# A change to a kernel

A Trainium2 kernel in raw Bass. Each change is traced through the code before it is run; then its result is given, and at the end why.

## The inputs

From the reference program:

~~~python
kernel_name = 'mk_seq_preln_d2_jaxref_r8_5db1d4'
~~~

The reference program's inputs, by name, type and shape:

~~~text
L0_attn_x: float32 [4, 512, 256]
L0_attn_Wq: float32 [256, 256]
L0_attn_bq: float32 [256]
L0_attn_Wkv: float32 [32, 256]
L0_attn_bkv: float32 [32]
L0_ffn_gate_w: float32 [2, 256]
L0_ffn_w_gate: float32 [2, 1024, 256]
L0_ffn_w_up: float32 [2, 1024, 256]
L0_ffn_w_down: float32 [2, 256, 1024]
L1_attn_W_xproj: float32 [48, 256]
L1_attn_W_dt: float32 [256, 32]
L1_attn_b_dt: float32 [256]
L1_attn_A_log: float32 [256, 8]
L1_attn_D_param: float32 [256]
L1_ffn_gate_w: float32 [64, 256]
L1_ffn_w_gate: float32 [64, 256, 176]
L1_ffn_w_up: float32 [64, 256, 176]
L1_ffn_w_down: float32 [64, 176, 256]
L1_ffn_sh_gate: float32 [352, 256]
L1_ffn_sh_up: float32 [352, 256]
L1_ffn_sh_down: float32 [256, 352]
~~~

## The kernel

This version passes the check below. Parts that the changes do not touch are left out, as marked.

~~~python
from contextlib import ExitStack
import concourse.bass as bass
from concourse import mybir
F32 = mybir.dt.float32
U32 = mybir.dt.uint32
I32 = mybir.dt.int32
ALU = mybir.AluOpType
ACT = mybir.ActivationFunctionType
AX = mybir.AxisListType.X
P = 128
B, L, D = 4, 512, 256
N = B * L
# ... lines 13 to 16 left out
FF = 1024
HALF = FF // 512
# ... lines 19 to 22 left out
CHAIN_AT = [0] + [TILE_AT[b] - S0 for b in range(1, B + 1)]
# ... lines 24 to 27 left out
GROUPS = K * NS // GROUP
PER_CHUNK = GROUPS // K
HS_RING = 3
E, CAP, TOPK, F1 = 64, 64, 6, 176
REST = F1 - P
PAIRS = E // 2
# ... lines 34 to 38 left out
FSH = 2 * F1
SH_ROWS = [128, 128, FSH - 256]
XW = D + E
PER_TOKEN = 4
SETS = PER_TOKEN // 2
EMPTY_STEP = CAP + PER_TOKEN
# ... lines 45 to 51 stand in the diff
ROOT = 9
LN = 3 * J + ROOT
AT_DIFF, AT = 5, 10
RT_SEL, RT_DIFF = J + 1, J + 2
RT_OPS = [J + 11, J + 17, J + 23, J + 27]
RT_AT = [sum(RT_OPS[0:b]) for b in range(B + 1)]
# ... lines 58 to 76 left out
def wait_from_one(eng, sem, count):
    if not isinstance(count, int) or count > 0:
        eng.wait_ge(sem, count)
def wait_apart(eng, passed, *waits):
    for sem, value in waits:
        wait_from_one(eng, sem, value)
    if any(not isinstance(v, int) for _, v in waits):
        eng.sem_inc(passed, 1)
def build(nc, x, wq_t, bq, wkv_t, bkv, gate0, wg0_t, wu0_t, wd0_t, wx_t, wdt_t, b_dt, a_log, d_par,
          gate1_t, wgu1, wd1, shg_t, shu_t, shd_t, out):
    with ExitStack() as ctx:
# ... lines 88 to 91 left out
        def sem(name):
            return ctx.enter_context(nc.semaphore(name))
        x_res = sb("x_res", [P, B * J, D])
        ident = sb("ident", [P, P])
        before_me = sb("before_me", [P, P])
        ones = sb("ones", [P, P])
        tok_local = sb("tok_local", [P, J])
        last_slot = sb("last_slot", [P, J])
        tok_value = sb("tok_value", [P, B * J])
# ... lines 101 to 103 left out
        slot_no = sb("slot_no", [E, CAP])
        sum_no = sb("sum_no", [P, PAIRS])
        zeros = sb("zeros", [P, XW])
# ... lines 107 to 111 left out
        big = sb("big", [P, 2 * K * 2 * FF + 2 * 8 * D])
        gu0 = big[:, 0:2 * K * 2 * FF].rearrange("p (e k g f) -> p e k g f", e=2, k=K, g=2)
        dn0 = big[:, 2 * K * 2 * FF:].rearrange("p (e c d) -> p e c d", e=2, c=8)
        front_sizes = dict(front_t=K * S0 * P, xn_f=J * D, xn_t=K * J * P, act_buf=4 * 512, mix=J * D, xs=S0 * D)
        front_area = sb("front_area", [P, sum(front_sizes.values())])
        in_front, start = {}, 0
        for name, size in front_sizes.items():
            in_front[name] = front_area[:, start:start + size]
            start += size
        pair_size = 4 * FSH + 3 * D
# ... lines 122 to 131 left out
        def pair_in(mem, at_gu, at_dn, mem_dn):
            gu1.append(mem[:, at_gu:at_gu + 4 * FSH].rearrange("p (a f) -> p a f", a=4))
            dn1.append((mem_dn[:, at_dn:at_dn + 2 * D], mem_dn[0:2 * REST, at_dn + 2 * D:at_dn + 3 * D]))
        def pairs_in(mem, count):
            for n in range(count):
                pair_in(mem, n * pair_size, n * pair_size + 4 * FSH, mem)
        pairs_in(big, AHEAD_IN_BIG)
        pairs_in(front_area, AHEAD_IN_FRONT)
        pair_in(big, AHEAD_IN_BIG * pair_size, AHEAD_IN_FRONT * pair_size, front_area)
        pairs_in(scan_area, AHEAD_IN_SCAN)
        pair_in(front_weights, 0, AHEAD_IN_SCAN * pair_size, scan_area)
# ... lines 143 to 148 left out
        w_g1 = sb("w_g1", [P, K, E])
        column_sums = sb("column_sums", [P, E])
# ... lines 151 to 169 left out
        slot_idx = sb("slot_idx", [P, B, J], U32)
        slot_w = sb("slot_w", [P, B, J])
        xs_end = front_sizes["front_t"] + 2 * J * D
        xs = [mem.rearrange("p (s d) -> p s d", s=S0) for mem in (in_front["xs"], front_area[:, xs_end - S0 * D:xs_end])]
# ... lines 174 to 191 left out
        sc = sb("sc", [P, J, E])
        sc66 = sb("sc66", [P, J, E + 2])
        sc_s = sb("sc_s", [P, 3, J])
        top = sb("top", [P, J, 8])
        marked = sb("marked", [P, J, E + 2])
        placed = att_s[:].rearrange("p r n -> p (r n)")[:, 0:J * E]
# ... lines 198 to 203 left out
        idx_get, idx_put = (att_s[:].rearrange("p r n -> p (r n)")[:, n:n + PAIRS].bitcast(U32)
                            for n in (J * E, J * E + PAIRS))
        area = bc[:].rearrange("p n l -> p (n l)")
        at = [0]
        def carve(n):
            at[0] += n
            return area[:, at[0] - n:at[0]]
        ids_t = carve(E)
        xg = [carve(XW) for _ in range(ROW_RING)]
        xg_t = carve(2 * K * P).rearrange("p (s k t) -> p s k t", s=2, k=K)
        sig1 = carve(2 * F1).rearrange("p (s f) -> p s f", s=2)
        h1 = carve(2 * (F1 + REST)).rearrange("p (s f) -> p s f", s=2)
        h1_t = carve(4 * P).rearrange("p (s c t) -> p s c t", s=2, c=2)
        pairs_in(carve(pair_size), 1)
# ... lines 218 to 225 stand in the diff
        ssm_ps = ps("ssm_ps")
# ... lines 227 to 238 stand in the diff
        w_attn_loaded = sem("w_attn_loaded")
        w_ffn_loaded = sem("w_ffn_loaded")
        w_ssm_loaded = sem("w_ssm_loaded")
        w_tail_loaded = sem("w_tail_loaded")
        pool_consts = sem("pool_consts")
# ... lines 244 to 298 left out
        gu1_filled = sem("gu1_filled")
        tanh1_ready = sem("tanh1_ready")
        silu1_steps = sem("silu1_steps")
        h1_ready = sem("h1_ready")
        gaps_clear = sem("gaps_clear")
        h1_turned = sem("h1_turned")
# ... lines 305 to 310 stand in the diff
        part_steps = sem("part_steps")
        out_ready = sem("out_ready")
        passed = {e: sem(f"passed_{e}") for e in ("sp", "pool", "pe", "dve")}
        plan = """
            ffn_load.0.0 attn_in.0.0 awake.0.0 attn_turn.0.0 awake.0.1 attn_in.1.0 attn_qkv.0.0 attn_qkv.0.1 attn_in.2.0
            attn_qkv.0.2 awake.0.2 awake.0.3 awake.0.4 attn_qkv.0.3 attn_score.0.0 attn_turn.1.0 awake.0.5 attn_qkv.1.0
# ... lines 317 to 351 left out
        def stage_of(name, batch, part="0"):
            return name, int(batch), int(part)
# ... lines 354 to 374 left out
        def run_pairs(part):
            for p in range(PAIRS):
                part(p)
        block = ctx.enter_context(nc.Block())
        @block.sync
        def _(sp):
# ... lines 381 to 384 left out
            sp.dma_start(x_res[:, 0:J, :], xv[:, 0:J, :]).then_inc(x_loaded[0], 16)
# ... lines 386 to 391 left out
            for b in range(1, B):
                sp.dma_start(x_res[:, b * J:(b + 1) * J, :], xv[:, b * J:(b + 1) * J, :]).then_inc(x_loaded[b], 16)
# ... lines 394 to 415 left out
            def ffn_out(b, _):
                wait_from_one(sp, yt_loaded, b * 16 * J)
                rows = ysorted_dram[b > 0].rearrange("(s p) d -> p s d", p=P)
                at = CHAIN_AT[b]
                if b:
                    sp.wait_ge(ysorted_clear, 16)
                for first, last in ((0, TILES_OF[b] - 1), (TILES_OF[b] - 1, TILES_OF[b])):
                    sp.wait_ge(y_copied, TILE_AT[b] + last)
                    sp.dma_start(rows[:, at + first:at + last, :], xs[b % 2][:, first:last, :]).then_inc(ys_stored, 16)
# ... lines 425 to 433 left out
            def places(b, _):
                wait_apart(sp, passed["sp"], (scores_copied, b + 1))
                sp.dma_start(table[0:N, :].rearrange("(b j p) d -> p b j d", b=B, p=P)[:, b, :, :],
                             xf[:]).then_inc(table_stored, 16)
            def ssm_exp(b, _):
                for j in range(J):
                    sp.dma_start(part_of[b * J + j].rearrange("p (r d) -> p r d", r=PER_TOKEN),
                                 zeros[:, 0:D].unsqueeze(1).broadcast_to([P, PER_TOKEN, D])).then_inc(parts_clear, 16)
            def weights(p):
# ... lines 443 to 456 left out
                else:
                    sp.wait_ge(down1_filled, p - RING + 1)
# ... lines 459 to 469 left out
            sp.wait_ge(pool_consts, 13)
            run(sp, dict(ffn_load=ffn_load, ffn_out=ffn_out, ssm_proj=ssm_proj, ssm_exp=ssm_exp, places=places,
                         weights_ahead=weights_ahead, weights_more=weights_more),
                [(misc, MISCS, ("ssm_proj",))])
            for p in range(RING - 1, PAIRS):
# ... lines 475 to 481 stand in the diff
        def _(pool):
            nc.gpsimd.memset(zeros[:], 0.0).then_inc(pool_consts, 1)
            nc.gpsimd.memset(ones[:], 1.0).then_inc(pool_consts, 1)
            nc.gpsimd.memset(ident[:], 0.0).then_inc(pool_consts, 1)
            pool.wait_ge(pool_consts, 3)
            nc.gpsimd.affine_select(out=ident[:], in_=ident[:], compare_op=ALU.not_equal, fill=1.0, base=0,
                                    pattern=[[-1, P]], channel_multiplier=1).then_inc(pool_consts, 1)
            nc.gpsimd.affine_select(out=before_me[:], in_=ones[:], compare_op=ALU.is_gt, fill=0.0, base=0,
                                    pattern=[[1, P]], channel_multiplier=-1).then_inc(pool_consts, 1)
            for dst, pattern, base, mult in ((tok_local[:], [[P, J]], 0, 1),
                                             (last_slot[:], [[-P, J]], SLOTS - 1, -1),
                                             (tok_value[:], [[-PER_TOKEN * L, B], [-PER_TOKEN * P, J]],
                                              PER_TOKEN * N, -PER_TOKEN),
# ... lines 495 to 498 left out
                                             (sum_no[:], [[0, PAIRS // SETS], [2, SETS]], 0, 0)):
                nc.gpsimd.iota(dst, pattern, base=base, channel_multiplier=mult,
# ... lines 501 to 503 left out
            for i, rows in enumerate(sorted_dram):
                into = rows.rearrange("(s p) d -> p s d", p=P)
                pool.dma_start(into, zeros[:, 0:D].unsqueeze(1).broadcast_to(into.shape)).then_inc(sorted_clear[i], 16)
            into = ysorted_dram[1].rearrange("(s p) d -> p s d", p=P)[:, S0:, :]
            pool.dma_start(into, zeros[:, 0:D].unsqueeze(1).broadcast_to(into.shape)).then_inc(ysorted_clear, 16)
            empty_rows = table[N:TABLE_ROWS, :].rearrange("(a p) d -> p a d", p=P)
            pool.dma_start(empty_rows, zeros[:].unsqueeze(1).broadcast_to(empty_rows.shape)
                           ).then_inc(scratch_clear, 16)
            def route_slots(b, _):
                wait_apart(pool, passed["pool"], (ln_steps[1], (b + 1) * LN), (route_steps, RT_AT[b + 1]))
                pool.wait_ge(sorted_clear[b > 0], 16)
                for j in range(J):
                    pool.indirect_dma_start(sorted_dram[b > 0], bass.IndirectOffsetOnAxis(slot_idx[:, b, j:j + 1], 0),
                                            xn_f[:, j, :], None).then_inc(rows_sorted, 16)
            def ffn_out(b, _):
                wait_apart(pool, passed["pool"], (ys_stored, (b + 1) * 32))
                for j in range(J):
                    pool.indirect_dma_start(xs[b % 2][:, j, :], None, ysorted_dram[b > 0],
                                            bass.IndirectOffsetOnAxis(slot_idx[:, b, j:j + 1], 0)).then_inc(yt_loaded, 16)
            def gates(b, _):
                wait_apart(pool, passed["pool"], (gate_steps, (b + 1) * GT), (ln_steps[3], (b + 1) * LN))
                nc.gpsimd.tensor_copy(xf[:, :, D:XW], sc66[:, :, 0:E]).then_inc(scores_copied, 1)
            def fetch(p):
                pool.indirect_dma_start(xg[p % ROW_RING], None, table,
                                        bass.IndirectOffsetOnAxis(idx_get[:, p:p + 1], 0)
                                        ).then_inc(xg_loaded[p % ROW_RING], 16)
            def tables(b, _):
# ... lines 531 to 533 left out
                pool.wait_ge(parts_clear, 16 * TILES)
                for p in range(ROW_RING):
                    fetch(p)
            run(pool, dict(route_slots=route_slots, ffn_out=ffn_out, gates=gates, tables=tables))
            for p in range(PAIRS):
                pool.wait_ge(yo_halves, 2 * (p + 1))
                if p + ROW_RING < PAIRS:
                    fetch(p + ROW_RING)
                if p >= SETS:
# ... lines 543 to 548 stand in the diff
            expert_of, gu_use, h_use = {}, {}, {}
            def transposes(blocks, *ready):
                slot, use = turn.next()
                wait_apart(pe, passed["pe"], (turn_moved, use - 1), *ready)
                for col, rows, width, src in blocks:
                    mm = pe.transpose(turn_ps[slot][0:width, col:col + rows], src, ident[0:rows, 0:rows])
# ... lines 555 to 565 left out
            def awake(b, _):
# ... lines 567 to 570 left out
                for _ in range(2):
                    pe.matmul(ssm_ps[:, 0:D], ident[:], zeros[:, 0:D], start=True, stop=True)
# ... lines 573 to 576 left out
            def attn_qkv(b, j):
# ... lines 578 to 581 left out
                for k in range(K):
                    mm = pe.matmul(turn_ps[slot][:, 0:QKV], xn_attn_t[:, k, j, :], w_qkv[:, k, :],
                                   start=(k == 0), stop=(k == K - 1))
                mm.then_inc(turn_filled, 1)
            def route_slots(b, _):
# ... lines 587 to 589 left out
                pe.matmul(misc_ps[:, 0:J], before_me[:], rt[:, 6, 0:J], start=True, stop=True)
                pe.matmul(misc_ps[:, J:2 * J], ones[:], rt[:, 6, 0:J], start=True, stop=True).then_inc(misc_filled, 1)
# ... lines 592 to 599 left out
            def ffn(b, s):
                j, half = s // HALF, s % HALF
# ... lines 602 to 604 left out
                for g, bank in ((0, gate_ps[slot]), (1, up_ps[slot])):
                    for k in range(K):
                        mm = pe.matmul(bank[:], xs_t[:, k, j, :],
                                       gu0[:, expert_of[b, j], k, g, half * 512:(half + 1) * 512],
# ... lines 609 to 614 left out
            def ffn_down(b, j):
# ... lines 616 to 618 left out
                for half in range(HALF):
                    for c in range(4):
                        mm = pe.matmul(misc_ps[:, 0:D], h0_t[:, half, c * P:(c + 1) * P],
                                       dn0[:, expert_of[b, j], half * 4 + c, :],
                                       start=(half == 0 and c == 0), stop=(half == HALF - 1 and c == 3))
# ... lines 624 to 627 left out
            def ssm_proj(b, _):
                _, use = misc.next()
                pe.wait_ge(misc_moved, use)
                for k in range(K):
                    mm = pe.matmul(misc_ps[0:R + 2 * NS, :], w_x[:, k, :], y_fm[:, k, :],
                                   start=(k == 0), stop=(k == K - 1))
                mm.then_inc(misc_filled, 1)
                for c in range(K):
                    _, use = misc.next()
                    pe.wait_ge(misc_moved, use)
                    pe.matmul(misc_ps[:], w_dt[:, c * P:(c + 1) * P], x_dbl[0:R, :], start=True, stop=True
                              ).then_inc(misc_filled, 1)
            def ssm_sum(b, g):
# ... lines 641 to 650 left out
                for n in range(GROUP):
                    last = g % PER_CHUNK == PER_CHUNK - 1 and n == GROUP - 1
                    for j in range(J):
                        mm = pe.matmul(ssm_ps[:, tokens[j]], hs[:, g % HS_RING, n, tokens[j]], ident[:],
                                       is_transpose=True, start=False, stop=last, skip_group_check=True)
                mm.then_inc(group_summed, 1)
            def gates_in(b, _):
                pe.wait_ge(w_tail_loaded, 16 * 5)
                if b == B - 1:
                    turn_tiles(x_res[:, b * J:(b + 1) * J, :], J, after_ssm=b)
# ... lines 661 to 664 left out
            def gates(b, _):
                _, use = misc.next()
                pe.wait_ge(misc_moved, use)
                for j in range(J):
                    for k in range(K):
                        turned = back_t if b == B - 1 else gate_t[b]
                        mm = pe.matmul(misc_ps[:, j * E:(j + 1) * E], turned[:, k, j, :], w_g1[:, k, :],
                                       start=(k == 0), stop=(k == K - 1))
                if b == 0:
                    for k in range(K):
                        mm = pe.matmul(misc_ps[:, J * E:(J + 1) * E], ones[:], w_g1[:, k, :],
                                       start=(k == 0), stop=(k == K - 1))
                mm.then_inc(misc_filled, 1)
            def places(b, _):
                transposes([(q * P, P, P, placed[:, q * P:(q + 1) * P]) for q in range(2)], (top_steps, (b + 1) * TOP))
            def shared_mm(b, m):
# ... lines 681 to 683 left out
                for g, bank in ((0, gate_ps[slot]), (1, up_ps[slot])):
# ... lines 685 to 692 left out
            def shared_out(b, h):
# ... lines 694 to 696 left out
                shared_down(misc_ps, h).then_inc(misc_filled, 1)
            def shared_down(bank, h):
                for jj in range(2):
                    for m, rows in enumerate(SH_ROWS):
# ... lines 701 to 711 left out
            def turn_rows(p):
# ... lines 713 to 715 left out
                for k in range(K):
                    mm = pe.transpose(turn_ps[0][:, k * P:(k + 1) * P], xg[slot][:, k * P:(k + 1) * P], ident[:])
# ... lines 718 to 728 left out
            def turn_h1(p):
# ... lines 730 to 734 left out
                pe.transpose(turn_ps[1][:, 0:P], mine[:, 2 * REST:], ident[:])
                pe.transpose(turn_ps[1][0:2 * REST, P:2 * P], mine[:, 0:2 * REST], ident[:]).then_inc(h1_turned, 1)
            def down1(p):
# ... lines 738 to 745 left out
                mm.then_inc(down1_filled, 1)
            def pair(p):
                gate_up1(p)
                if p + 1 < PAIRS:
                    turn_rows(p + 1)
                if p >= 1:
# ... lines 752 to 757 stand in the diff
            turn_h1(PAIRS - 1)
            down1(PAIRS - 2)
# ... lines 760 to 768 stand in the diff
                                   start=(k == 0), stop=(k == PER_TOKEN - 1))
                mm.then_inc(parts_summed, 1)
        @block.scalar
        def _(act):
            act.preload_act_table_set("exp_and_others")
            turn, misc, gu, _ = rings()
            def move_turned(out_ap, of_bank):
                slot, use = turn.next()
                act.wait_ge(turn_filled, use + 1)
                nc.scalar.copy(out_ap, of_bank(turn_ps[slot])).then_inc(turn_moved, 1)
# ... lines 779 to 785 left out
            def attn_qkv(b, j):
# ... lines 787 to 789 left out
                nc.scalar.copy(qkv[:, j, :], turn_ps[slot][:, 0:QKV]).then_inc(turn_moved, 1)
# ... lines 791 to 809 left out
            def ffn_down(b, j):
                _, use = misc.next()
                act.wait_ge(misc_filled, use + 1)
                nc.scalar.copy(xs[b % 2][:, j, :], misc_ps[:, 0:D]).then_inc(misc_moved, 1)
# ... lines 814 to 822 left out
            def ssm_proj(b, _):
# ... lines 824 to 826 left out
                nc.scalar.copy(x_dbl[:], misc_ps[0:R + 2 * NS, :]).then_inc(misc_moved, 1)
                wait_from_one(act, dbu_ready, b * GROUPS)
                for c in range(K):
                    _, use = misc.next()
                    act.wait_ge(misc_filled, use + 1)
                    nc.scalar.activation(sp_z[:, c, :], misc_ps[:], ACT.Identity, bias=bdt_col[:, c:c + 1]
# ... lines 833 to 844 left out
            def ssm_delta(b, _):
                act.wait_ge(dve_consts, 6)
                for i, square in enumerate((soft_s0, soft_s1)):
# ... lines 848 to 880 left out
            def tables(b, _):
                move_turned(ids_t, lambda bank: bank[:, 0:E])
# ... lines 883 to 887 left out
            def move_rows(p):
                act.wait_ge(xg_turned, p + 1)
                nc.scalar.copy(xg_t[:, p % 2, :, :], turn_ps[0][:, 0:K * P].rearrange("p (k t) -> p k t", k=K)
                               ).then_inc(xgt_ready, 1)
            def move_h1(p):
                act.wait_ge(h1_turned, p + 1)
                nc.scalar.copy(h1_t[:, p % 2, :, :], turn_ps[1][:, 0:2 * P].rearrange("p (c t) -> p c t", c=2)
                               ).then_inc(h1t_ready, 1)
            def pair(p):
                act.wait_ge(gu1_filled, p + 1)
                wait_from_one(act, h1_ready, 3 * (p - 1))
                nc.scalar.activation(sig1[:, p % 2, :], gate_ps[p % 2][:, 0:F1], ACT.Tanh, scale=0.5
                                     ).then_inc(tanh1_ready, 1)
                if p + 1 < PAIRS:
                    move_rows(p + 1)
                if p >= 1:
                    move_h1(p - 1)
# ... lines 905 to 911 stand in the diff
        def _(dve):
            turn, misc, gu, silu_ring = rings()
            tt, ts, stt = nc.vector.tensor_tensor, nc.vector.tensor_scalar, nc.vector.scalar_tensor_tensor
            reduce, recip = nc.vector.tensor_reduce, nc.vector.reciprocal
            def wide(ap, n):
                return ap.unsqueeze(2).broadcast_to([P, ap.shape[1], n])
            def norm(n, b, dst):
                s, w, mv = ln_steps[n], ln_w[n], ln_mv[n]
                for j in range(J):
                    nc.vector.bn_stats(ln_st[n][:, j, :], x_res[:, b * J + j, :]).then_inc(s, 1)
# ... lines 922 to 925 left out
                ts(w[:, 0, :], mv[:, :, 1], EPS, None, ALU.add).then_inc(s, 1)
# ... lines 927 to 929 left out
                ts(r.bitcast(I32), v.bitcast(I32), -0.5, float(HALF_EXPONENT), ALU.mult, ALU.add).then_inc(s, 1)
                dve.wait_ge(s, root + 2)
                tt(t, r, r, ALU.mult).then_inc(s, 1)
                dve.wait_ge(s, root + 3)
                tt(t, t, v, ALU.mult).then_inc(s, 1)
                dve.wait_ge(s, root + 4)
                stt(out=t, in0=t, scalar=-10.0 / 3.0, in1=t, op0=ALU.add, op1=ALU.mult).then_inc(s, 1)
                dve.wait_ge(s, root + 5)
                stt(out=r, in0=t, scalar=5.0, in1=r, op0=ALU.add, op1=ALU.mult).then_inc(s, 1)
                dve.wait_ge(s, root + 6)
                tt(t, r, r, ALU.mult).then_inc(s, 1)
                dve.wait_ge(s, root + 7)
                stt(out=t, in0=t, scalar=-0.5 / CUBE ** 3, in1=v, op0=ALU.mult, op1=ALU.mult).then_inc(s, 1)
                dve.wait_ge(s, root + 8)
                stt(out=r, in0=t, scalar=1.5 / CUBE, in1=r, op0=ALU.add, op1=ALU.mult).then_inc(s, 1)
# ... lines 945 to 948 left out
            def apply_norm(n, b, dst, j):
                ts(dst[:, j, 0:D], x_res[:, b * J + j, :], ln_mv[n][:, j, 0:1], ln_w[n][:, 2, j:j + 1],
# ... lines 951 to 958 left out
            def attn_score(b, _):
# ... lines 960 to 964 left out
                tt(qkv, qkv, b_qkv[:].unsqueeze(1).broadcast_to([P, J, QKV]), ALU.add).then_inc(attn_steps, 1)
                dve.wait_ge(attn_steps, b * AT + 1)
                tt(w4, q4, k4, ALU.mult).then_inc(attn_steps, 1)
                dve.wait_ge(attn_steps, b * AT + 2)
                reduce(score, mix.rearrange("p j (h d) -> p (j h) d", h=H), AX, ALU.add).then_inc(attn_steps, 1)
                dve.wait_ge(attn_steps, b * AT + 3)
                reduce(best, score.unsqueeze(2), AX, ALU.max).then_inc(attn_steps, 1)
                dve.wait_ge(attn_steps, b * AT + 4)
                tt(diff, score, best, ALU.subtract).then_inc(attn_steps, 1)
            def attn_add(b, _):
                v4 = qkv[:, :, D + HD:QKV].unsqueeze(2).broadcast_to([P, J, H, HD])
                dve.wait_ge(attn_exp, b + 1)
                reduce(den, ex.unsqueeze(2), AX, ALU.add).then_inc(attn_steps, 1)
# ... lines 978 to 980 left out
                tt(prob, ex, rec, ALU.mult).then_inc(attn_steps, 1)
                dve.wait_ge(attn_steps, b * AT + 8)
                tt(w4, v4, prob.rearrange("p (j h) -> p j h", j=J).unsqueeze(3).broadcast_to([P, J, H, HD]),
                   ALU.mult).then_inc(attn_steps, 1)
                dve.wait_ge(attn_steps, b * AT + 9)
                xb = x_res[:, bass.ds(b * J, J), :]
                tt(xb, xb, mix, ALU.add).then_inc(attn_steps, 1)
                wait_apart(dve, passed["dve"], (attn_steps, (b + 1) * AT))
            def route_gate(b, _):
# ... lines 990 to 993 left out
                if b == 0:
                    dve.wait_ge(w_attn_loaded, 16 * 3)
                    tt(g0_row[:, 1, :], g0_row[:, 1, :], g0_row[:, 0, :], ALU.subtract).then_inc(gap_ready, 1)
# ... lines 997 to 1003 left out
                ts(rt[:, 6, 0:J], gap, 0.0, None, ALU.is_gt).then_inc(s, 1)
                stt(out=rt[:, 2, 0:J], in0=gap, scalar=-1.0, in1=gap, op0=ALU.mult, op1=ALU.min).then_inc(s, 1)
            def route_slots(b, _):
                s = route_steps
                dve.wait_ge(route_exp, b + 1)
                ts(rt[:, 4, 0:J], rt[:, 3, 0:J], 1.0, None, ALU.add).then_inc(s, 1)
# ... lines 1010 to 1013 left out
                nc.vector.tensor_copy(rt[:, 7, :], misc_ps[:, 0:2 * J]).then_inc(misc_moved, 1)
                dve.wait_ge(misc_moved, use + 1)
                nc.vector.tensor_tensor_scan(rt[:, 8, 0:J], ones[:, 0:J], rt[:, 7, J:2 * J], 0.0,
                                             ALU.mult, ALU.add).then_inc(s, 1)
                tt(rt[:, 9, 0:J], rt[:, 7, 0:J], rt[:, 7, J:2 * J], ALU.subtract).then_inc(s, 1)
# ... lines 1019 to 1021 left out
                tt(rt[:, 10, 0:J], rt[:, 6, 0:J], last_slot[:], ALU.mult).then_inc(s, 1)
                dve.wait_ge(s, RT_AT[b] + J + 7)
                tt(rt[:, 11, 0:J], rt[:, 9, 0:J], rt[:, 8, 0:J], ALU.add).then_inc(s, 1)
                dve.wait_ge(s, RT_AT[b] + J + 8)
                tt(rt[:, 12, 0:J], tok_local[:], rt[:, 11, 0:J], ALU.subtract).then_inc(s, 1)
                dve.wait_ge(s, RT_AT[b] + J + 9)
                tt(slot_idx[:, b, :], rt[:, 12, 0:J], rt[:, 10, 0:J], ALU.add).then_inc(s, 1)
                ts(rt_ex[:, b, :], tile_thr[:], rt[0:1, 8, J - 1:J], None, ALU.is_le).then_inc(s, 1)
            def chain_rows(b):
                s, n = route_steps, RT_AT[b] + J + 6
                count, edge0, edge1, tiles0, tiles1 = (rt_sums[:, row, :] for row in range(5))
                def col(of, g):
                    return of[:, g:g + 1]
                rank0, rank1, part = rt[:, 12, 0:J], rt[:, 11, 0:J], rt[:, 5, 0:J]
                before = col(count, b - 1) if b > 1 else 0.0
                dve.wait_ge(s, n)
                stt(out=rank1, in0=rt[:, 9, 0:J], scalar=before, in1=rt[:, 8, 0:J], op0=ALU.add, op1=ALU.add).then_inc(s, 1)
                ts(col(count, b), rt[:, 8, J - 1:J], before, None, ALU.add).then_inc(s, 1)
                dve.wait_ge(s, n + 2)
                below = rt_tiles[:, 0:J * b]
                ts(below, counts_down[:, J * (B - 1 - b):J * (B - 1)], col(count, b), float(P), ALU.is_gt, ALU.mult
                   ).then_inc(s, 1)
                stt(out=rank0, in0=tok_local[:], scalar=float(L * (b - 1)), in1=rank1, op0=ALU.add, op1=ALU.subtract
                    ).then_inc(s, 1)
                dve.wait_ge(s, n + 3)
                reduce(col(edge0, b), below, AX, ALU.add).then_inc(s, 1)
                dve.wait_ge(s, n + 5)
                ts(col(edge1, b), col(edge0, b), -1.0, float(CHAIN_AT[b + 1] * P), ALU.mult, ALU.add).then_inc(s, 1)
                n += 6
                dve.wait_ge(s, n)
                if b > 1:
                    for row in (0, 1):
                        tt(col((tiles0, tiles1)[row], b), col((edge0, edge1)[row], b), col((edge0, edge1)[row], b - 1),
# ... lines 1055 to 1058 left out
                ts(rt_ex[:, b, :], tile_at[:], first0[0:1, b:b + 1], None, ALU.is_ge).then_inc(s, 1)
                row1 = rt[:, 1, 0:J]
                ts(row1, rank1, col(edge0, 1), None, ALU.add).then_inc(s, 1)
                n += 2
                row0 = rank0
                for g in range(1, b):
                    dve.wait_ge(s, n)
                    ts(part, rank1, col(edge1, g), col(tiles0, g + 1), ALU.is_ge, ALU.mult).then_inc(s, 1)
                    dve.wait_ge(s, n + 1)
                    tt(row1, row1, part, ALU.add).then_inc(s, 1)
                    n += 2
                for g in range(1, b):
                    added = rt[:, 5, J:2 * J] if g == 1 else rt[:, 1, J:2 * J]
                    ts(added, rank0, col(edge0, g), col(edge1 if g == 1 else tiles1, g), ALU.is_ge, ALU.mult).then_inc(s, 1)
                n += b - 1
                for g in range(1, b):
                    added = rt[:, 5, J:2 * J] if g == 1 else rt[:, 1, J:2 * J]
                    dve.wait_ge(s, n)
                    tt(row0, row0, added, ALU.add).then_inc(s, 1)
                    n += 1
                dve.wait_ge(s, n)
                tt(row1, row1, row0, ALU.subtract).then_inc(s, 1)
                dve.wait_ge(s, n + 1)
                tt(row1, row1, rt[:, 6, 0:J], ALU.mult).then_inc(s, 1)
                dve.wait_ge(s, n + 2)
                tt(slot_idx[:, b, :], row0, row1, ALU.add).then_inc(s, 1)
# ... lines 1085 to 1098 left out
            def ffn_out(b, _):
                dve.wait_ge(yt_loaded, (b + 1) * 16 * J)
                for j in range(J):
                    xt = x_res[:, b * J + j, :]
# ... lines 1103 to 1108 left out
            def ssm_proj(b, _):
                if b == 0:
                    dve.wait_ge(a_ready, 1)
                    for c in range(K):
                        ts(d_diag[:, c, :], ident[:], d_col[:, c:c + 1], None, ALU.mult).then_inc(diag_ready, 1)
                    ts(a_col[:], a_col[:], -1.0, None, ALU.mult).then_inc(a_ready, 1)
            def ssm_delta(b, _):
                s, done = z_steps, b * ZS
                dve.wait_ge(sp_funcs, b * SF + 3)
                stt(out=delta, in0=soft_t, scalar=1.0, in1=delta, op0=ALU.add, op1=ALU.mult).then_inc(s, 1)
                dve.wait_ge(sp_funcs, b * SF + 4)
                stt(out=soft_t, in0=soft_t, scalar=3.0, in1=sp_e, op0=ALU.add, op1=ALU.mult).then_inc(s, 1)
# ... lines 1121 to 1126 left out
                stt(out=delta, in0=sp_z, scalar=0.0, in1=soft_t, op0=ALU.max, op1=ALU.add).then_inc(s, 1)
            def ssm(b, g):
                c, n0 = g // PER_CHUNK, g % PER_CHUNK * GROUP
                flat = "p n l -> p (n l)"
                buf, at = hs[:, g % HS_RING, :, :], b * GROUPS + g
                if g == 0:
                    dve.wait_ge(bc_loaded, (b + 1) * 16)
                if n0 == 0:
                    dve.wait_ge(z_steps, (b + 1) * ZS)
                    tt(sp_z[:, c, :], delta[:, c, :], y_fm[:, c, :], ALU.mult).then_inc(du_ready, 1)
                    dve.wait_ge(du_ready, b * K + c + 1)
                wait_from_one(dve, group_summed, at - HS_RING + 1)
                tt(buf, sp_z[:, c, :].unsqueeze(1).broadcast_to([P, GROUP, L]), bc[:, n0:n0 + GROUP, :], ALU.mult
                   ).then_inc(dbu_ready, 1)
                dve.wait_ge(da_ready, at * GROUP + GROUP)
                dve.wait_ge(dbu_ready, at + 1)
                nc.vector.tensor_tensor_scan(buf.rearrange(flat), d_a[:, g % 2, :, :].rearrange(flat),
                                             buf.rearrange(flat), 0.0, ALU.mult, ALU.add).then_inc(scanned, 1)
                dve.wait_ge(scanned, at + 1)
                tt(buf, buf, bc[:, NS + n0:NS + n0 + GROUP, :], ALU.mult).then_inc(hc_ready, 1)
            def ssm_add(b, c):
                dve.wait_ge(group_summed, b * GROUPS + (c + 1) * PER_CHUNK)
                xb = x_res[:, b * J:(b + 1) * J, c * P:(c + 1) * P]
                tt(xb, xb, ssm_ps[:].rearrange("p (j d) -> p j d", j=J), ALU.add).then_inc(x_after_ssm, 1)
# ... lines 1151 to 1155 left out
            def gates(b, _):
# ... lines 1157 to 1159 left out
                lg = misc_ps[:, 0:J * E].rearrange("p (j e) -> p j e", j=J)
# ... lines 1161 to 1163 left out
                if b == 0:
                    nc.vector.tensor_copy(column_sums[:], misc_ps[:, J * E:(J + 1) * E]).then_inc(raw_steps, 1)
                    dve.wait_ge(raw_steps, 1)
                reduce(sc_s[:, 0, :], lg, AX, ALU.max).then_inc(s, 1)
                dve.wait_ge(s, b * GT + 1)
                tt(sc[:], lg, wide(sc_s[:, 0, :], E), ALU.subtract).then_inc(misc_moved, 1)
                dve.wait_ge(gate_exp, b + 1)
                shares(b)
            def scores_of_raw(b, lg):
                s, below = gate_steps, att_s[:].rearrange("p r n -> p (r n)")[:, 0:J * E].rearrange("p (j e) -> p j e", j=J)
                for j in range(J):
                    stt(out=below[:, j, :], in0=column_sums[:], scalar=ln_mv[3][:, j, 0:1], in1=lg[:, j, :],
# ... lines 1176 to 1178 left out
                reduce(sc_s[:, 0, :], below, AX, ALU.min).then_inc(s, 1)
                dve.wait_ge(s, b * GT + 1)
                tt(sc[:], wide(sc_s[:, 0, :], E), below, ALU.subtract).then_inc(raw_steps, 1)
# ... lines 1182 to 1185 left out
            def shares(b):
                s = gate_steps
                reduce(sc_s[:, 1, :], sc[:], AX, ALU.add).then_inc(s, 1)
# ... lines 1189 to 1192 left out
                tt(sc66[:, :, 0:E], sc[:], wide(sc_s[:, 2, :], E), ALU.mult).then_inc(s, 1)
                wait_apart(dve, passed["dve"], (s, (b + 1) * GT))
            def places(b, _):
# ... lines 1196 to 1208 left out
                by_half = placed.rearrange("p (q h e) -> p h q e", q=2, h=2)
                for h in range(2):
                    at = b * J + 2 * h
                    stt(out=by_half[:, h, :, :], in0=marked[:, 2 * h:2 * h + 2, 0:E], scalar=-3.0,
                        in1=wide(tok_value[:, at:at + 2], E), op0=ALU.is_equal, op1=ALU.mult).then_inc(s, 1)
            values_turned = {}
            def rounds(b, m):
# ... lines 1216 to 1225 left out
                if last == ROUNDS:
                    nc.vector.tensor_copy(later, keep[CAP:P, ::-1]).then_inc(s, 1)
                    dve.wait_ge(s, b * RD + 2 * ROUNDS + 1)
                    tt(held, keep[0:CAP, :], later, ALU.max).then_inc(s, 1)
# ... lines 1230 to 1232 left out
            def shared_out(b, h):
                _, use = misc.next()
                dve.wait_ge(misc_filled, use + 1)
                xb = x_res[:, bass.ds(b * J + 2 * h, 2), :]
                tt(xb, xb, misc_ps[:].rearrange("p (j d) -> p j d", j=2), ALU.add).then_inc(misc_moved, 1)
            nc.vector.memset(d_a, 0.0).then_inc(dve_consts, 1)
            nc.vector.memset(work[:], 0.0).then_inc(dve_consts, 1)
            nc.vector.memset(sc66[:, :, E:E + 1], -1.0).then_inc(dve_consts, 1)
            nc.vector.memset(sc66[:, :, E + 1:E + 2], -2.0).then_inc(dve_consts, 1)
            for i in range(2):
                nc.vector.memset(soft_col[:, i:i + 1], SOFT_SHIFT[i]).then_inc(dve_consts, 1)
            def tables(b, _):
                stt(out=ids_z, in0=held, scalar=0.0, in1=slot_no[:], op0=ALU.is_equal, op1=ALU.mult
                    ).then_inc(ids_steps, 1)
                dve.wait_ge(ids_steps, 1)
                for half in range(2):
                    stt(out=ids[:, half, :], in0=ids_z, scalar=float(PER_TOKEN * N), in1=held, op0=ALU.add, op1=ALU.subtract
# ... lines 1250 to 1252 left out
                by_pair = ids_t.rearrange("p (n e) -> p n e", e=2)
                for e in range(2):
                    rows = slice(e * CAP, (e + 1) * CAP)
                    stt(out=idx_put[rows, :], in0=by_pair[rows, :, e], scalar=float(e), in1=sum_no[rows, :],
                        op0=ALU.add, op1=ALU.add).then_inc(ids_steps, 1)
                dve.wait_ge(ids_steps, 5)
                ts(idx_get.bitcast(I32), idx_put.bitcast(I32), float(PER_TOKEN * TABLE_ROWS - 1), None, ALU.min
                   ).then_inc(ids_steps, 1)
                dve.wait_ge(ids_steps, 6)
                ts(idx_get, idx_get, 2, None, ALU.logical_shift_right).then_inc(ids_steps, 1)
# ... lines 1263 to 1271 left out
            def weigh(p):
                par, slot, at_yo = p % 2, p % ROW_RING, p % YO_RING
                dve.wait_ge(down1_filled, p + 1)
                wait_from_one(dve, rows_put[at_yo], 16 * (p // YO_RING))
                for e in range(2):
                    rows = slice(e * CAP, (e + 1) * CAP)
                    col = D + e + 2 * p
                    ts(yo[rows, at_yo, :], y_ps[par][rows, 0:D], xg[slot][rows, col:col + 1], None,
                       ALU.mult).then_inc(yo_halves, 1)
            def pair(p):
# ... lines 1282 to 1284 left out
                stt(out=s, in0=s, scalar=1.0, in1=gate_ps[par][:, 0:F1], op0=ALU.add, op1=ALU.mult
                    ).then_inc(silu1_steps, 1)
                dve.wait_ge(silu1_steps, p + 1)
                for rows, first, last, to in ((slice(0, P), REST, F1, 2 * REST), (slice(0, CAP), 0, REST, REST),
                                              (slice(CAP, P), 0, REST, 0)):
                    stt(out=h1[rows, par, to:to + last - first], in0=sig1[rows, par, first:last], scalar=0.5,
# ... lines 1291 to 1296 stand in the diff
            for h in range(2):
                dve.wait_ge(last_filled, h + 1)
                xb = x_res[:, bass.ds((B - 1) * J + 2 * h, 2), :]
# ... lines 1300 to 1314 stand in the diff
    import concourse.bacc as bacc
    from concourse.bass_utils import run_bass_kernel_spmd
    def arr(name, *axes):
        a = np.asarray(inputs[name])
        return np.ascontiguousarray(a.transpose(axes) if axes else a)
    down = arr("L1_ffn_w_down").reshape(PAIRS, 2, F1, D)
    arrays = {
        "x": arr("L0_attn_x").reshape(N, D),
# ... lines 1323 to 1330 left out
        "wgu1": np.ascontiguousarray(np.concatenate(
            [arr(name).reshape(PAIRS, 2 * K, P, F1) for name in ("L1_ffn_w_gate", "L1_ffn_w_up")],
            axis=3)),
        "wd1": np.ascontiguousarray(np.concatenate(
            [np.concatenate([down[:, 0, REST:], down[:, 1, REST:]], axis=2).reshape(PAIRS, -1),
             np.concatenate([down[:, 1, 0:REST], down[:, 0, 0:REST]], axis=1).reshape(PAIRS, -1)], axis=1)),
# ... lines 1337 to 1342 left out
    args.append(nc.dram_tensor("out_rows", (N, D), F32, kind="ExternalOutput").ap())
# ... lines 1344 to 1346 left out
~~~

## The check

Each version is built for the chip and then run in the instruction-level simulator with its race detector on. The run must end, and the outputs must be finite and agree with the reference within bounds. A version can fail by a data race, a semaphore race, a deadlock, NaN or inf, wrong values, a read of memory that it has not written, or a refusal by the build. The simulator fills memory that was never written with NaN and refuses most reads of bytes that still belong to an earlier tile.

## Change 1, to the kernel above

~~~diff
--- before.py
+++ after.py
@@ -45,7 +45,13 @@
 TABLE_ROWS = N + P
 PART_ROWS = PER_TOKEN * N + E * EMPTY_STEP
 YO_RING = 4
+WAKE_LAST = 14
 TILES = B * J
+LATE = TILES // 2
+BY_PE = [*range(LATE, TILES), LATE - 1]
+BY_DVE = [*range(LATE - 1)]
+OUT_ORDER = [i for two in zip(BY_DVE, BY_PE) for i in two] + BY_PE[len(BY_DVE):]
+CLEAR_FROM = PAIRS - LATE - 1
 EPS = 1e-5
 HALF_EXPONENT = 0x5F3759DF
 CUBE = 8.0 / 3.0
@@ -218,8 +224,12 @@
         pairs_in(row_area, 1)
         yo = carve(YO_RING * D).rearrange("p (s d) -> p s d", s=YO_RING)
         part_size = PER_TOKEN * D
-        parts = [mem[:, n * part_size:(n + 1) * part_size] for mem, count in ((big, 8), (front_area, 5), (area, 3))
-                 for n in range(count)]
+        parts = [mem[:, at:at + part_size]
+                 for mem, base, count in ((big, 0, 4), (front_area, 2 * part_size, 4),
+                                          (big, 2 * pair_size, 6), (front_area, 0, 2))
+                 for at in range(base, base + count * part_size, part_size)]
+        reached, reach, late = placed[:, 0:E], placed[:, E:E + 3], placed[:, E + 8:E + 8 + LATE]
+        late_idx = placed[:, E + 16:E + 16 + LATE].bitcast(U32)
         gate_ps = [ps("gate_ps0"), ps("gate_ps1")]
         up_ps = [ps("up_ps0"), ps("up_ps1")]
         turn_ps = [ps("turn_ps0"), ps("turn_ps1")]
@@ -227,12 +237,13 @@
         misc_ps = ps("misc_ps")
         y_ps = [ssm_ps, misc_ps]
         banks = (*gate_ps, *up_ps, *turn_ps, ssm_ps, misc_ps)
-        sum_ps = {i: banks[i // 2][:, 0:D] for i in range(0, TILES, 2)}
+        sum_ps = {i: banks[n % 8][:, n // 8 * D:(n // 8 + 1) * D] for n, i in enumerate(BY_PE)}
         sorted_dram = [nc.dram_tensor(f"sorted_dram{i}", (rows, D), F32).ap() for i, rows in enumerate((SLOTS, CHAIN))]
         ysorted_dram = [nc.dram_tensor(f"ysorted_dram{i}", (rows, D), F32).ap() for i, rows in enumerate((SLOTS, CHAIN))]
         bc_dram = nc.dram_tensor("bc_dram", (2 * NS, L), F32).ap()
         table = nc.dram_tensor("table", (TABLE_ROWS, XW), F32).ap()
         part_rows = nc.dram_tensor("part_rows", (PART_ROWS, D), F32).ap()
+        part_of_token = part_rows[0:PER_TOKEN * N, :].rearrange("(n r) d -> n (r d)", r=PER_TOKEN)
         part_of = part_rows[0:PER_TOKEN * N, :].rearrange("(i p r) d -> i p (r d)", p=P, r=PER_TOKEN)
         x_loaded = [sem(f"x_loaded{b}") for b in range(B)]
         w_qkv_loaded = sem("w_qkv_loaded")
@@ -305,6 +316,9 @@
         h1t_ready = sem("h1t_ready")
         down1_filled = sem("down1_filled")
         yo_halves = sem("yo_halves")
+        reach_steps = sem("reach_steps")
+        reach_turned = sem("reach_turned")
+        late_clear = sem("late_clear")
         rows_put = [sem(f"rows_put{i}") for i in range(YO_RING)]
         part_loaded = [sem(f"part_loaded{i}") for i in range(TILES)]
         parts_summed = sem("parts_summed")
@@ -475,7 +489,7 @@
                 weights(p)
             for put in rows_put:
                 sp.wait_ge(put, 16 * PAIRS // YO_RING)
-            for i in range(TILES):
+            for i in range(LATE):
                 sp.dma_start(parts[i], part_of[i]).then_inc(part_loaded[i], 16)
             sp.wait_ge(out_stored, 16 * TILES)
         @block.gpsimd
@@ -543,6 +557,14 @@
                     pool.wait_ge(rows_put[(p - SETS) % YO_RING], 16 * ((p - SETS) // YO_RING + 1))
                 pool.indirect_dma_start(part_rows, bass.IndirectOffsetOnAxis(idx_put[:, p:p + 1], 0),
                                         yo[:, p % YO_RING, :], None, compute_op=ALU.add).then_inc(rows_put[p % YO_RING], 16)
+            pool.wait_ge(reach_steps, 7)
+            pool.wait_ge(late_clear, LATE)
+            for put in rows_put:
+                pool.wait_ge(put, 16 * PAIRS // YO_RING)
+            for n in range(LATE):
+                pool.indirect_dma_start(parts[LATE + n], None, part_of_token,
+                                        bass.IndirectOffsetOnAxis(late_idx[:, n:n + 1], 0),
+                                        bounds_check=N - 1, oob_is_err=False).then_inc(part_loaded[LATE + n], 16)
         @block.tensor
         def _(pe):
             turn, misc, gu, _ = rings()
@@ -752,6 +774,13 @@
                     turn_h1(p - 1)
                 if p >= 2:
                     down1(p - 2)
+                if p == 5:
+                    pe.wait_ge(reach_steps, 2)
+                    pe.transpose(up_ps[0][0:1, 0:P], reach[:, 0:1], ident[:]).then_inc(reach_turned, 1)
+                if p == 9:
+                    pe.wait_ge(reach_steps, 3)
+                    pe.matmul(up_ps[0][:, P:P + 1], ones[0:1, :], reach[0:1, 1:2], start=True, stop=True
+                              ).then_inc(reach_turned, 1)
             turn_rows(0)
             pe.wait_ge(gu_used, shared_used[B - 1])
             run_pairs(pair)
@@ -760,9 +789,11 @@
             down1(PAIRS - 1)
             for h in range(2):
                 shared_down(up_ps[h], h).then_inc(last_filled, 1)
-            for i in range(0, TILES, 2):
+            for _ in range(WAKE_LAST):
+                pe.matmul(misc_ps[:, D:2 * D], ident[:], zeros[:, 0:D], start=True, stop=True)
+            for n, i in enumerate(BY_PE):
                 pe.wait_ge(part_loaded[i], 16)
-                if banks[i // 2] in up_ps:
+                if banks[n % 8] in up_ps:
                     pe.wait_ge(last_added, 2)
                 for k in range(PER_TOKEN):
                     mm = pe.matmul(sum_ps[i], ident[:], parts[i][:, k * D:(k + 1) * D],
@@ -905,7 +936,7 @@
             move_rows(0)
             run_pairs(pair)
             move_h1(PAIRS - 1)
-            for n, i in enumerate(i0 + half for i0 in range(0, TILES, 2) for half in (1, 0)):
+            for n, i in enumerate(OUT_ORDER):
                 act.wait_ge(out_ready, n + 1)
                 act.dma_start(out[i * P:(i + 1) * P, :], x_res[:, i, :]).then_inc(out_stored, 16)
         @block.vector
@@ -1291,6 +1322,29 @@
                         in1=gate_ps[par][rows, F1 + first:F1 + last], op0=ALU.mult, op1=ALU.mult).then_inc(h1_ready, 1)
                 if p >= 2:
                     weigh(p - 2)
+                if p == 3:
+                    stt(out=reached, in0=ids_t, scalar=float(PER_TOKEN * N), in1=ids_t, op0=ALU.is_lt, op1=ALU.mult
+                        ).then_inc(reach_steps, 1)
+                    dve.wait_ge(reach_steps, 1)
+                    reduce(reach[:, 0:1], reached, AX, ALU.max).then_inc(reach_steps, 1)
+                if p == 7:
+                    dve.wait_ge(reach_turned, 1)
+                    reduce(reach[0:1, 1:2], up_ps[0][0:1, 0:P], AX, ALU.max).then_inc(reach_steps, 1)
+                if p == 11:
+                    dve.wait_ge(reach_turned, 2)
+                    ts(reach[:, 2:3], up_ps[0][:, P:P + 1], -1.0, float(PER_TOKEN * N), ALU.mult, ALU.add
+                       ).then_inc(reach_steps, 1)
+                    dve.wait_ge(reach_steps, 4)
+                    ts(late, tok_value[:, LATE:TILES], reach[:, 2:3], float(N), ALU.is_lt, ALU.mult
+                       ).then_inc(reach_steps, 1)
+                    dve.wait_ge(reach_steps, 5)
+                    stt(out=late, in0=tok_value[:, LATE:TILES], scalar=-1.0 / PER_TOKEN, in1=late, op0=ALU.mult, op1=ALU.add
+                        ).then_inc(reach_steps, 1)
+                    dve.wait_ge(reach_steps, 6)
+                    ts(late_idx, late, float(N), None, ALU.add).then_inc(reach_steps, 1)
+                if CLEAR_FROM <= p < CLEAR_FROM + LATE:
+                    dve.wait_ge(down1_filled, CLEAR_FROM - 1)
+                    nc.vector.memset(parts[LATE + p - CLEAR_FROM], 0.0).then_inc(late_clear, 1)
             run_pairs(pair)
             for p in (PAIRS - 2, PAIRS - 1):
                 weigh(p)
@@ -1300,15 +1354,16 @@
                 tt(xb, xb, up_ps[h][:].rearrange("p (j d) -> p j d", j=2), ALU.add).then_inc(last_added, 1)
             dve.wait_ge(last_added, 2)
             half = part_size // 2
-            for i in range(0, TILES, 2):
-                part, xt = parts[i + 1], x_res[:, i + 1, :]
-                dve.wait_ge(part_loaded[i + 1], 16)
-                tt(part[:, 0:half], part[:, 0:half], part[:, half:2 * half], ALU.add).then_inc(part_steps, 1)
-                dve.wait_ge(part_steps, 2 * (i // 2) + 1)
-                tt(xt, xt, part[:, 0:D], ALU.add).then_inc(part_steps, 1)
-                dve.wait_ge(part_steps, 2 * (i // 2) + 2)
-                tt(xt, xt, part[:, D:2 * D], ALU.add).then_inc(out_ready, 1)
-                dve.wait_ge(parts_summed, i // 2 + 1)
+            for n, i in enumerate(BY_PE):
+                if n < len(BY_DVE):
+                    part, xt = parts[BY_DVE[n]], x_res[:, BY_DVE[n], :]
+                    dve.wait_ge(part_loaded[BY_DVE[n]], 16)
+                    tt(part[:, 0:half], part[:, 0:half], part[:, half:2 * half], ALU.add).then_inc(part_steps, 1)
+                    dve.wait_ge(part_steps, 2 * n + 1)
+                    tt(xt, xt, part[:, 0:D], ALU.add).then_inc(part_steps, 1)
+                    dve.wait_ge(part_steps, 2 * n + 2)
+                    tt(xt, xt, part[:, D:2 * D], ALU.add).then_inc(out_ready, 1)
+                dve.wait_ge(parts_summed, n + 1)
                 tt(x_res[:, i, :], x_res[:, i, :], sum_ps[i], ALU.add).then_inc(out_ready, 1)
 def kernel(**inputs):
     import numpy as np
~~~

### Trace

1. The hunks, in order.
- Constants: WAKE_LAST=14, TILES=16, LATE=8, BY_PE=[8..15,7], BY_DVE=[0..6], OUT_ORDER, CLEAR_FROM=32-8-1=23.
- `parts` is laid out anew over `big` and `front_area`. `reached`, `reach`, `late` and `late_idx` are carved from `placed`.
- `sum_ps` gets nine half-bank regions. `part_of_token` is a new DRAM view.
- Semaphores `reach_steps`, `reach_turned` and `late_clear` are new.
- SP loads only parts 0..7. Pool gathers parts 8..15 by `late_idx`.
- PE adds a transpose at p=5 and a matmul at p=9, both in `up_ps[0]`, then 14 matmuls into `misc_ps[:, D:2*D]` and a nine-tile sum loop.
- ACT stores by OUT_ORDER. DVE adds the reach arithmetic, eight memsets and a new tail loop.

2. Order of outputs. zip gives 0,8,1,9,2,10,3,11,4,12,5,13,6,14, and `BY_PE[7:]` adds 15,7: sixteen distinct tiles. DVE at n=0 raises `out_ready` for 0 then 8, at n=6 for 6 then 14, at n=7 for 15 and at n=8 for 7. ACT's wait `n + 1` names the same tile each time, and `out_stored` still ends at 16*16.

3. Layout of `parts`. F1=176 and FSH=352, so pair_size=1408+768=2176. `big` is 8192+4096=12288 columns: five pairs (10880) and exactly 1408 left for the split pair. Parts 0-3 take big 0..4096. Parts 8-13 take big 4352..10496, inside pair slots 2, 3, 4. Parts 14-15 take front 0..2048, inside the first front slot, number 5. Parts 4-7 take front 2048..6144. No two overlap.

4. Can a memset hit weights still in use? The value of RING stands in left-out lines; the two extra slots (one in `area`, one in `row_area`) and the scan slots are consistent with 15. With 15, slots 2..5 are last used by pairs 17..20. DVE waits `down1_filled >= CLEAR_FROM - 1` = 22, meaning down1(0..21) are complete, and `weigh(21)` at p=23 already waited for that value. PE matmuls complete in program order, so gate_up1(21) is complete too. The printed bound covers slot 5: 5+15=20. The memsets run at p=23..30, giving `late_clear`=8, which Pool waits for.

5. Can SP's parts overwrite live weights? Front 2048..6144 spans slots 5, 6 and 7. SP waits for every `rows_put` at 16*8=128, which follows every weigh and so every down1. This closes.

6. Scratch in `placed`. It has 256 columns: reached 0:64, reach 64:67, late 72:80, late_idx 80:88; idx_get starts at 256. The last reader of old `placed` is the PE transpose in places, long before `ids_t` exists. `ids_t` is the first carve in `area` and no weight pair covers it; DVE has already read it for idx_put.

7. Counts of `reach_steps`: 1 and 2 at p=3, 3 at p=7, 4,5,6,7 at p=11. Each dependent DVE op waits for the preceding value, and Pool waits for 7. PE at p=5 waits for 2, and DVE pair(3) needs at most down1(1), already issued. DVE p=7 needs PE's p=5 transpose. PE p=9 needs DVE p=7, which needs down1(5), issued in PE pair(7). DVE p=11 needs PE p=9. There is no cycle.

8. `up_ps[0]` contents. PE passed `gu_used, shared_used[B - 1]`, so the shared readers are finished. The transpose writes row 0, columns 0:128. DVE's max finishes before PE's matmul, through `reach_steps` 3. The matmul has K=1, M=128, N=1 and copies the maximum to all partitions. DVE reads it after `reach_turned` 2. Later shared_down rewrites the bank; its PE predecessors depend on h1 from DVE pair(31), after DVE's own wait for 4. Each DVE op here has at most one PSUM tensor input.

9. Arithmetic. Filled entries are 4t and empties 4N or above, so the maximum is 4tmax. `reach[:,2]` = 4N-4tmax. tok_value=4N-4t is smaller exactly when t>tmax, giving N, else 0. Then -tok/4 adds t-N, and adding N gives t or t+N. All values stay below 4096 and the factors are exact. `bounds_check=N - 1` passes t and skips t+N. A skipped row keeps the memset zero, and its DRAM rows are zero since nothing was added there. tok_value columns 8..15 match tiles 8..15, and `part_of_token` row t is the same 1024 floats as `part_of`.

10. DRAM order. Pool waits for all `rows_put` before gathering, `parts_clear` was awaited in tables, and each gather has its own `part_loaded[8+n]`.

11. Tail sum on PE. n=0..7 use banks 0..7 at 0:256, and n=8 uses `gate_ps[0][:, 256:512]`. Banks 2 and 3 wait for `last_added` 2. ssm_ps and misc_ps columns 0:256 were last read by weigh(30) and weigh(31), which precede the gathers through `rows_put`. turn_ps readers precede down1(31). part_steps values at n=6 are 13 and 14, matching the waits.

12. Do the wake matmuls race with weigh(31)? They write misc_ps columns 256:512, unawaited, and DVE reads columns 0:256 of the same bank after `down1_filled` 32. The bytes are disjoint, but the Trainium skill states that two engines in one bank and quadrant at one time collide, disjoint columns included. Between down1(31) and the wake stand both shared_down calls, 2*2*3=12 fp32 matmuls of 256 columns, while weigh(31) is two 256-column DVE ops. Overlap in time is improbable, yet no semaphore forbids it.

13. The same question at n=8: PE writes bank 0's upper half while DVE's read of sum_ps[8] in the lower half is not awaited. PE has seven further tiles to sum between them, each gated by its own gather, so they are apart in time but not ordered by a semaphore.

14. Weighing. Values, counts, layout and addresses agree. The riskiest access is the wake write into misc_ps. At byte level it is closed by `misc_ps[:, D:2 * D]` against `y_ps[par][rows, 0:D]`, and in time by the shared_down calls before it. If the detector treats any unordered pair in one bank as a conflict, a data race comes first. No other fault was found, so a pass is the forecast, with that reservation.

Verdict before the run: it passes the check (chance of passing: 66 in 100).

### Result

The version failed with a data race.

~~~text
PsumBankConflict: PSUM bank conflict (core 0): PE WRITE(misc_ps) and the earlier DVE READ(misc_ps) both use PSUM bank 7, partitions 0-31, and nothing orders them: the earlier instruction is DVE instruction #1114 and engine PE is only synchronized with DVE instructions through #1111.
Prior Instruction I-7722 : DVE TensorScalarPtr wait:S[rows_put3]>=112 out=[dt.float32@bc_set+7392:[[8192, 64], [1, 256]]] in=[dt.float32@misc_ps_set:[[512, 64], [1, 256]], dt.float32@bc_set+2622:[[8192, 64], [1, 1]]] op0=AluOpType.mult reverse0=False op1=AluOpType.bypass reverse1=False apply_transpose=False is_tensor_scalar_addr=False is_scalar_tensor_tensor=False is_tensor_tensor_scan=False negate_second_output=False  update:S[yo_halves]++1
Current Instruction I-4798 :  PE Matmult out=[dt.float32@misc_ps_set+256:[[512, 128], [1, 256]]] in=[dt.float32@zeros_set:[[320, 128], [1, 256]], dt.float32@ident_set:[[128, 128], [1, 128]]] start_tensor_calc=True stop_tensor_calc=True tile_size=(128, 128) tile_position=(0, 0) 
~~~

## Trying a fix

Step 12 names this pair: I-4798 is a wake write at misc_ps+256, I-7722 is weigh(31)'s first read, DVE #1114, while PE is ordered only through #1111. PE must wait for `yo_halves` 64. Step 13's `gate_ps[0]` pair needs `out_ready` 2 before n=8.

~~~diff
--- before.py
+++ after.py
@@ -790,8 +790,11 @@
             for h in range(2):
                 shared_down(up_ps[h], h).then_inc(last_filled, 1)
+            pe.wait_ge(yo_halves, 2 * PAIRS)
             for _ in range(WAKE_LAST):
                 pe.matmul(misc_ps[:, D:2 * D], ident[:], zeros[:, 0:D], start=True, stop=True)
             for n, i in enumerate(BY_PE):
                 pe.wait_ge(part_loaded[i], 16)
+                if n >= len(banks):
+                    pe.wait_ge(out_ready, 2 * (n - len(banks) + 1))
                 if banks[n % 8] in up_ps:
                     pe.wait_ge(last_added, 2)
~~~

Both halves of weigh(31) raise `yo_halves` to 64, so every wake write follows them. At n=8 the value 2 of `out_ready` follows the DVE read of `sum_ps[8]`. Neither wait forms a cycle: weigh(31) needs down1(31) and an earlier scatter, and DVE's n=0 needs PE's n=0 and SP's part 0. The remaining risk is a second fault in the late gathers, the memsets or the left-out lines. Chance of passing: 85 in 100.

The patched version passed the check.

The pass confirms the two waits together; neither was run alone, and nothing was run on a chip. The patch cures both pairs. The wait for `yo_halves` 64 is needed because the wake stays in `misc_ps`: in `turn_ps[0]` it would likely do without that wait, though the wait that orders PE behind `move_rows(31)` is left out. Given up is the overlap of the wake matmuls with `weigh(31)`.

## Why change 1 failed

The PSUM page of the Trainium skill gives the deciding rule: two engines may not use one bank and 32-partition quadrant at one time, even at disjoint columns. The check asks for an order between them. Before the change, PE's next write to this bank was a sum behind `part_loaded[14]`, which SP raised after every `rows_put`. The same rule decides n = 8, the first reuse of a sum bank. On a chip an overlap in time raises `PSUM_COLLISION` and mostly gives the reader wrong data, so harm is possible; no chip run shows how often.

The trace in hindsight. Step 12 found the exact pair and the right rule, then set it aside as "Overlap in time is improbable, yet no semaphore forbids it". The check asks for an order, not for likelihood. The timing guess was also unsound: `weigh(31)` stands behind `wait_from_one(dve, rows_put[at_yo], 16 * (p // YO_RING))`, a DMA completion, while no printed wait held the wake loop for it. Step 14 then let disjoint columns close the access "at byte level", which the rule cited in step 12 does not allow.

Step 13 made the same error. At n = 8 PE writes `banks[0][:, 256:512]` while DVE's read of `sum_ps[8]` is unawaited; different gathers order nothing. The patched version waits there for `out_ready` 2, which DVE reaches exactly after reading `sum_ps[8]`. Whether the check would report this pair alone was not run.

Step 9 also holds a false bound that did no harm: "All values stay below 4096". With N = 2048, `tok_value` is 4096 at t = 1024, the maximum 4tmax can reach 8188, and the constant `float(PER_TOKEN * N)` is 8192. These integers are still exact in fp32, so the arithmetic holds.

To carry over. When a change adds an access to PSUM, such as a warm-up or half-bank matmul, find every other engine's nearest reads and writes in the same bank and 32-partition quadrant, at any column, and name the wait that orders the new access against each. Disjoint columns or work queued in between do not replace that wait.
